# A change to a kernel

A Trainium2 kernel in raw Bass. Each change is traced through the code before it is run; then its result is given, and at the end why.

## The inputs

From the reference program:

~~~python
kernel_name = 'mk_hybrid_d1_jaxref_r8_a1f707'
~~~

The reference program's inputs, by name, type and shape:

~~~text
L0_attn_a_x: float32 [8, 512, 128]
L0_attn_a_Wq: float32 [128, 128]
L0_attn_a_Wk: float32 [128, 128]
L0_attn_a_Wv: float32 [128, 128]
L0_attn_a_g_scale: float32 []
L0_attn_b_Wq: float32 [128, 1024]
L0_attn_b_Wk: float32 [128, 1024]
L0_attn_b_Wv: float32 [128, 1024]
L0_attn_b_Wo: float32 [1024, 128]
L0_attn_b_rel_bias_table: float32 [32, 16]
L0_ffn_w_router: float32 [128, 8]
L0_ffn_w1: float32 [8, 128, 512]
L0_ffn_b1: float32 [8, 512]
L0_ffn_w2: float32 [8, 512, 128]
L0_ffn_b2: float32 [8, 128]
~~~

## The kernel

This version passes the check below. Parts that the changes do not touch are left out, as marked.

~~~python
import math
from contextlib import ExitStack
import numpy as np
import concourse.bass as bass
from concourse import mybir
F32 = mybir.dt.float32
F32R = mybir.dt.float32r
BF16 = mybir.dt.bfloat16
I32 = mybir.dt.int32
ALU = mybir.AluOpType
ACT = mybir.ActivationFunctionType
AX = mybir.AxisListType
P = 128
B, S, D = 8, 512, 128
TB = S // P
NT = B * TB
N_TOK = B * S
HEADS = 16
DA = D // HEADS
VW = 32
DH = 64
PAIRS = HEADS // 2
GROUPS = HEADS // 4
HID = 512
HC = HID // P
E_N, TOPK = 8, 2
CAP = int(1.5 * 4 * 256 * TOPK / E_N)
CT = CAP // P
N_SLOT = E_N * CAP
ROW = D + 2
LN_EPS = 1e-5
# ... lines 32 to 34 left out
REL = 1024
WREL = S + (TB - 1) * P
class Signal:
    BASE = 1
    made = []
    def __init__(self, sem, per, primed=True):
        self.sem, self.per, self.base = sem, per, self.BASE if primed else 0
        if primed:
            Signal.made.append(self)
    def at(self, b, k):
        return self.base + b * self.per + k
def prime(eng):
    while Signal.made:
        eng.sem_inc(Signal.made.pop().sem, Signal.BASE)
def wait(eng, signal, b, k):
    eng.wait_ge(signal.sem, signal.at(b, k))
class Chain:
    def __init__(self, eng, sem):
        self.eng, self.sem, self.n = eng, sem, 0
# ... lines 54 to 61 left out
class NormSignals:
    def __init__(self, sem, tag):
        self.step = Signal(sem(f"ln_step_{tag}"), 2 * TB)
        self.var = Signal(sem(f"ln_var_{tag}"), 1)
        self.rstd = Signal(sem(f"ln_rstd_{tag}"), 1)
        self.ready = Signal(sem(f"xn_ready_{tag}"), TB)
# ... lines 68 to 88 stand in the diff
                            ALU.pow).then_inc(sig.rstd.sem, 1)
class Router:
    STATS, MOMENTS, VAR, ROWS, TURNED = TB, 2 * TB, 2 * TB + 1, 3 * TB + 1, 3 * TB + 2
    TOP, SHIFTED = TURNED + 1, TURNED + 2
    FIRST, SECOND = SHIFTED + 1, SHIFTED + 7
    CHOSEN = SHIFTED + 12
    BEFORE = CHOSEN + 1 + TB
# ... lines 96 to 103 stand in the diff
            return own(name, [P, *lead, TB, E_N])
        self.stats, self.moments = own("ln_stats", [P, TB, 6]), own("ln_moments", [P, TB, 2])
        self.var, self.rstd = own("ln_vareps", [P, TB]), own("ln_r", [P, TB])
        self.rows = own("rows", [P, TOPK, TB, ROW])
        self.xT = own("xT", [D, S])
        self.w = own("w_router", [D, E_N])
        self.shifted, self.ex, self.ex2, self.eq, self.rank, self.chosen = [
            wide(n) for n in ("shifted", "ex", "ex2", "eq", "rank", "chosen")]
        self.oh, self.prod = wide("oh", TOPK), wide("prod", TOPK)
        self.over, self.place = wide("over"), wide("place")
        self.before = own("before", [P, TB + 1, E_N])
        self.rev, self.base = own("rev", [P, E_N]), own("base", [P, E_N])
        self.token_no = own("token_no", [P, NT, 1], I32)
        self.top, self.wm, self.tot, self.rtot = [own(n, [P, TB]) for n in ("top", "wm", "tot", "rtot")]
        self.m, self.addr = own("m", [P, TOPK, TB]), own("addr", [P, TOPK, TB])
        self.slot = own("slot", [P, TOPK, TB], I32)
        self.const, self.w_in = sem(f"r_const{f}"), sem(f"r_w_in{f}")
        self.step = Signal(sem(f"r_step{f}"), self.SLOTS)
        self.pow_done = Signal(sem(f"r_pow{f}"), 1)
        self.turn_ps, self.logit_ps, self.count_ps = [Signal(sem(f"r_{n}{f}"), 1) for n in ("turn", "logits", "counts")]
        self.ex_ready = Signal(sem(f"r_ex{f}"), 1)
# ... lines 125 to 130 stand in the diff
        return t.unsqueeze(1).to_broadcast([P, TB, E_N])
    def load(self, sp):
        sp.dma_start(self.w[:, :], self.g["w_router"]).then_inc(self.w_in, 16)
    def constants(self, pool):
        nc = self.nc
        nc.gpsimd.iota(self.rev[:, :], pattern=[[-1, E_N]], base=E_N, channel_multiplier=0,
                       allow_small_or_imprecise_dtypes=True).then_inc(self.const, 1)
        nc.gpsimd.iota(self.base[:, :], pattern=[[CAP, E_N]], base=0, channel_multiplier=0,
                       allow_small_or_imprecise_dtypes=True).then_inc(self.const, 1)
        nc.gpsimd.iota(self.token_no[:, :, :], pattern=[[P, NT], [0, 1]], base=0,
                       channel_multiplier=1).then_inc(self.const, 1)
# ... lines 142 to 148 stand in the diff
        dve.sem_inc(self.g["passed"], 1)
        for i in range(TB):
            V.bn_aggr(self.moments[:, i, :], self.stats[:, i, :]).then_inc(self.step.sem, 1)
        wait(dve, self.step, b, self.MOMENTS)
        V.tensor_scalar_add(self.var[:, :], self.moments[:, :, 1], LN_EPS).then_inc(self.step.sem, 1)
    def norm_rows(self, dve, b):
# ... lines 155 to 161 stand in the diff
        wait(dve, self.turn_ps, b, 1)
        self.nc.vector.tensor_copy(self.xT[:, :], turned).then_inc(self.step.sem, 1)
    def shift(self, dve, b, logits):
        V = self.nc.vector
        wait(dve, self.logit_ps, b, 1)
        V.tensor_reduce(self.top[:, :], logits, AX.X, ALU.max).then_inc(self.step.sem, 1)
        wait(dve, self.step, b, self.TOP)
        V.tensor_tensor(self.shifted[:, :, :], logits, self.per_tile(self.top[:, :]), ALU.subtract).then_inc(self.step.sem, 1)
    def pick(self, dve, b, k):
        V, step = self.nc.vector, self.step
        values, at = ((self.ex, self.FIRST), (self.ex2, self.SECOND))[k]
        if k == 0:
            wait(dve, self.ex_ready, b, 1)
        V.tensor_reduce(self.m[:, k, :], values[:, :, :], AX.X, ALU.max).then_inc(step.sem, 1)
        wait(dve, step, b, at)
        V.tensor_tensor(self.eq[:, :, :], values[:, :, :], self.per_tile(self.m[:, k, :]), ALU.is_equal).then_inc(step.sem, 1)
        wait(dve, step, b, at + 1)
        V.tensor_tensor(self.rank[:, :, :], self.eq[:, :, :], self.per_expert(self.rev[:, :]), ALU.mult).then_inc(step.sem, 1)
# ... lines 180 to 185 left out
        if k == 0:
            V.scalar_tensor_tensor(out=self.ex2[:, :, :], in0=self.oh[:, 0, :, :], scalar=-2.0, in1=self.ex[:, :, :],
                                   op0=ALU.mult, op1=ALU.add).then_inc(step.sem, 1)
            wait(dve, step, b, at + 5)
    def run_counts(self, dve, b):
        V, step = self.nc.vector, self.step
        V.tensor_tensor(self.chosen[:, :, :], self.oh[:, 0, :, :], self.oh[:, 1, :, :], ALU.add).then_inc(step.sem, 1)
        V.tensor_copy(self.before[:, 0, :], self.before[:, TB, :]).then_inc(step.sem, 1)
# ... lines 194 to 201 left out
        V, step = self.nc.vector, self.step
# ... lines 203 to 211 left out
        V, step = self.nc.vector, self.step
# ... lines 213 to 215 left out
    def address(self, dve, b):
        V, step = self.nc.vector, self.step
# ... lines 218 to 230 left out
    def turn(self, pe, b, turned, free):
        wait(pe, self.step, b, self.ROWS)
        free()
        for i in range(TB):
            last = self.nc.tensor.transpose(turned[:, i * P:(i + 1) * P], self.rows[:, 0, i, 0:D], self.g["ident"][:, :])
        last.then_inc(self.turn_ps.sem, 1)
    def logits(self, pe, b, out, free):
        wait(pe, self.step, b, self.TURNED)
        pe.wait_ge(self.w_in, 16)
        free()
        for i in range(TB):
            last = self.nc.tensor.matmul(out[:, i * E_N:(i + 1) * E_N], self.xT[:, i * P:(i + 1) * P], self.w[:, :],
                                         start=True, stop=True)
        last.then_inc(self.logit_ps.sem, 1)
    def counts(self, pe, b, out, free):
        wait(pe, self.step, b, self.BEFORE)
        free()
        self.nc.tensor.matmul(out, self.g["upper"][:, :], self.chosen[:, :, :].rearrange("p t e -> p (t e)"),
                              start=True, stop=False)
        self.nc.tensor.matmul(out, self.g["ones"][:, :], self.before[:, 0:TB, :].rearrange("p t e -> p (t e)"),
                              start=False, stop=True).then_inc(self.count_ps.sem, 1)
    def exps(self, act, b):
# ... lines 253 to 273 left out
def setup(nc, g, sem):
    ident, ident_low, upper = g["ident"], g["ones"], g["upper"]
# ... lines 276 to 278 left out
    blank, rows = g["blank"], g["rows"]
    with ExitStack() as mem:
        onehot = mem.enter_context(nc.sbuf_tensor("bucket_onehot", [BUCKETS, REL], F32))
        table = mem.enter_context(nc.sbuf_tensor("bias_table", [BUCKETS, HEADS], F32))
        rows_ps = mem.enter_context(nc.psum_tensor("bias_rows_ps", [HEADS, REL], F32))
        block = mem.enter_context(nc.Block())
# ... lines 285 to 295 left out
        def _(act):
            act.wait_ge(table_ps, 1)
            for q in range(2):
                nc.scalar.activation(rows[:, q * 512:q * 512 + 512], rows_ps[:, q * 512:q * 512 + 512],
                                     ACT.Copy, scale=-1.0).then_inc(table_sb, 1)
# ... lines 301 to 303 left out
        def _(pe):
            pe.wait_ge(table_in, 32)
            for q in range(2):
                last = nc.tensor.matmul(rows_ps[:, q * 512:q * 512 + 512], table[:, :],
                                        onehot[:, q * 512:q * 512 + 512], start=True, stop=True)
            last.then_inc(table_ps, 1)
# ... lines 310 to 324 left out
def attention_a(nc, g, sem):
    ctx = ExitStack()
    with ctx:
        def sb(name, shape, dt=F32):
            return ctx.enter_context(nc.sbuf_tensor(name, shape, dt))
# ... lines 330 to 336 stand in the diff
        xn_ready = Signal(sem("xn_ready_a"), TB)
        xn = sb("xn_a", [P, TB, D])
# ... lines 339 to 354 left out
        probs = [sb(f"probs_a{n}", [P, 4, 2 * S]) for n in range(2)]
# ... lines 356 to 363 left out
        o_ps = ps("o_ps", S)
# ... lines 365 to 375 left out
        v_ready = Signal(sem("v_ready"), GROUPS)
# ... lines 377 to 385 left out
        NCH = 32
# ... lines 387 to 390 left out
        p_ready = Signal(sem("p_ready"), NCH)
        av_done = Signal(sem("av_done"), 8)
# ... lines 393 to 395 left out
        res_done = Signal(sem("res_done_a"), 4)
        q_dram, k_dram = g["q_parts"], g["k_parts"]
        block = ctx.enter_context(nc.Block())
# ... lines 399 to 412 left out
                sp.sem_inc(g["passed_sp"], 1)
# ... lines 414 to 429 left out
                sp.sem_inc(g["passed_sp"], 1)
# ... lines 431 to 435 left out
                    sp.sem_inc(g["passed_sp"], 1)
# ... lines 437 to 605 left out
            def finish(b, grp):
                wait(dve, oT_ps, b, grp + 1)
                o_t = t_ps[:, :].rearrange("p (t h w) -> p t h w", t=TB, h=4)
                nc.vector.reciprocal(inv_sum[:, :, :], o_t[:, :, :, DA]).then_inc(on_step.sem, 1)
                wait(dve, on_step, b, 2 * grp + 1)
                nc.vector.tensor_tensor(o_norm[:, :, :, :], o_t[:, :, :, 0:DA],
                                        inv_sum[:, :, :].unsqueeze(3).to_broadcast([P, TB, 4, DA]),
                                        ALU.mult).then_inc(on_step.sem, 1)
                wait(dve, on_step, b, 2 * grp + 2)
                x_part = x_res[:, bass.ds(b * TB, TB), grp * 4 * DA:(grp + 1) * 4 * DA]
                nc.vector.tensor_tensor(x_part, x_part, o_norm[:, :, :, :].rearrange("p t h d -> p t (h d)"),
                                        ALU.add).then_inc(res_done.sem, 1)
# ... lines 618 to 687 left out
        def _(pe):
            pe.wait_ge(w_in, 48)
            for n in range(3):
                last = nc.tensor.transpose(t_ps[:, n * P:(n + 1) * P], w_raw[:, n, :], g["ident"][:, :])
# ... lines 692 to 700 left out
                        last = nc.tensor.transpose(aux_ps[:, i * P:(i + 1) * P], xn[:, i, :], g["ident"][:, :])
# ... lines 702 to 735 left out
            def values(b, q, n):
                grp, half = q // 2, q % 2
                if n == 0:
                    wait(pe, p_ready, b, 4 * q + 4)
                    if half == 0:
                        wait(pe, v_ready, b, grp + 1)
                        wait(pe, o_copied, b, grp)
                for hh in range(4):
                    last = nc.tensor.matmul(o_ps[hh * VW:(hh + 1) * VW, :],
                                            v_ext[:, half * 2 + n, grp * 4 + hh, :],
                                            probs[q % 2][:, hh, n * S:(n + 1) * S],
                                            start=(half == 0 and n == 0), stop=(half == 1 and n == 1),
                                            skip_group_check=True)
                if n == 1:
                    last.then_inc(av_done.sem, 1)
# ... lines 751 to 761 left out
            counts = aux_ps[:, S + TB * E_N:S + 2 * TB * E_N]
# ... lines 763 to 797 left out
def experts(nc, g, sem, f, target):
    ctx = ExitStack()
    with ctx:
        def sb(name, shape, dt=F32):
            return ctx.enter_context(nc.sbuf_tensor(f"{name}_f{f}", shape, dt))
        def ps(name, cols):
            return ctx.enter_context(nc.psum_tensor(f"{name}_f{f}", [P, cols], F32))
        two = range(2)
        w1, w2 = sb("w1", [D, E_N, HID]), sb("w2", [P, E_N, HC, D])
        loaded = [sem(f"e_loaded{f}_{e}") for e in range(E_N)]
        rows = sb("rows", [P, E_N, CT, ROW])
# ... lines 809 to 817 left out
        o_ps, ob_ready, og_ready, sent = (sem(f"{n}{f}") for n in ("o_ps", "ob_ready", "og_ready", "e_sent"))
        there = 16 * 3
        b1, b2 = g["e_b1"], g["e_b2"]
        block = ctx.enter_context(nc.Block())
        @block.sync
        def _(sp):
            src = g["slots"][f].rearrange("(e c p) w -> e p c w", e=E_N, p=P)
# ... lines 825 to 828 left out
            if f == 0:
# ... lines 830 to 834 left out
                for h in range(HEADS):
                    row = flat[h, P - 1:P - 1 + P * (REL - 1)].rearrange("(p r) -> p r", r=REL - 1)[:, 0:WREL]
                    sp.dma_start(wb["bias"][:, h, :], row).then_inc(wb["loaded"], 16)
        @block.tensor
        def _(pe):
            def turn(e):
                pe.wait_ge(loaded[e], there)
                if e >= 1:
                    pe.wait_ge(rT_ready, e)
                for c in range(CT):
                    last = nc.tensor.transpose(T_ps[:, c * P:(c + 1) * P], rows[:, e, c, 0:D], g["ident"][:, :])
                last.then_inc(rT_ps, 1)
# ... lines 847 to 855 left out
            for e in range(E_N):
# ... lines 857 to 861 left out
                for c in range(CT):
                    for m in range(HC):
                        last = nc.tensor.matmul(O_ps[e % 2][:, c * D:(c + 1) * D], hT[e % 2][:, m, c * P:(c + 1) * P],
# ... lines 865 to 882 left out
        def _(dve):
            for e in range(E_N):
                dve.wait_ge(o_ps, e + 1)
                if e >= 2:
                    dve.wait_ge(og_ready, e - 1)
                nc.vector.tensor_tensor(o_b[e % 2][:, :, :], O_ps[e % 2][:, 0:CT * D].rearrange("p (c d) -> p c d", d=D),
                                        b2[:, e, :].unsqueeze(1).to_broadcast([P, CT, D]), ALU.add).then_inc(ob_ready, 1)
                dve.wait_ge(loaded[e], there)
                dve.wait_ge(ob_ready, e + 1)
                nc.vector.tensor_tensor(o_g[:, e, :, :], o_b[e % 2][:, :, :],
                                        rows[:, e, :, D:D + 1].to_broadcast([P, CT, D]), ALU.mult).then_inc(og_ready, 1)
        @block.gpsimd
        def _(pool):
            for e in range(E_N):
# ... lines 897 to 899 left out
                for c in range(CT):
                    nc.gpsimd.indirect_dma_start(target, bass.IndirectOffsetOnAxis(ap=rows[:, e, c, ROW - 1:ROW].bitcast(I32), axis=0),
                                                 o_g[:, e, c, :], None, bounds_check=N_TOK - 1, oob_is_err=False,
                                                 compute_op=ALU.add).then_inc(sent, 16)
            pool.wait_ge(sent, 16 * CT * E_N)
def attention_b(nc, g, sem):
    ctx = ExitStack()
    with ctx:
        def sb(name, shape, dt=F32):
            return ctx.enter_context(nc.sbuf_tensor(name, shape, dt))
# ... lines 910 to 950 stand in the diff
        inv_in = Signal(sem("inv_in"), 32 * PAIRS, primed=False)
        ctx_ready = Signal(sem("ctx_ready"), PAIRS)
# ... lines 953 to 985 stand in the diff
                row = g["inv_rows"][n]
# ... lines 987 to 992 stand in the diff
                sp.sem_inc(g["passed_sp"], 1)
                for s in two:
                    sp.dma_start(inv_row[n % 2][own(s), :],
                                 row[s].rearrange("t p -> (t p)").unsqueeze(0).to_broadcast([DH, S])).then_inc(inv_in.sem, 16)
            def store_x(b):
# ... lines 998 to 1009 stand in the diff
            batch(0, False, True)
            for b in range(1, B - 1):
# ... lines 1012 to 1014 left out
            sp.wait_ge(x_out, 16 * B)
        @block.gpsimd
# ... lines 1017 to 1037 left out
        def _(pe):
            pe.wait_ge(g["wb"]["loaded"], 16 * (4 + HEADS))
            def rows_T(b):
                wait(pe, ln.ready, b, TB)
                since(pe, qk_ready, b, 0)
                for i in range(TB):
                    last = nc.tensor.transpose(m_ps[:, i * P:(i + 1) * P], xn[:, i, :], g["ident"][:, :])
                last.then_inc(xT_ps.sem, 1)
            def make_v(b, m):
                if m == 0:
                    wait(pe, xT_ready, b, 1)
# ... lines 1049 to 1056 stand in the diff
            def project(b, n, part):
                if part == 1:
                    wait(pe, qk_ready, b, 2 * n + 1)
# ... lines 1060 to 1069 stand in the diff
                n, i = k // TB, k % TB
                if i == 0:
                    wait(pe, qk_ready, b, 2 * n + 2)
                since(pe, low_ready, b, 2 * k - 2)
                for s in two:
# ... lines 1075 to 1110 stand in the diff
                if (d, part) == X_AT:
                    rows_T(b)
# ... lines 1113 to 1119 stand in the diff
                at = laps(b, s, more)
                for part in two:
                    for e, d in at:
                        if 0 <= d < ND:
# ... lines 1124 to 1146 stand in the diff
                for d in range(FIRST, LAST):
                    step(b, d, True, b - 1)
            for d in range(FIRST, LAST):
# ... lines 1150 to 1156 stand in the diff
                since(act, qk_ps, b, 0)
                wait(act, xT_ps, b, 1)
                nc.scalar.activation(xT[:, :], m_ps[:, :], ACT.Copy).then_inc(xT_ready.sem, 1)
# ... lines 1160 to 1166 stand in the diff
                if part == 0:
                    since(act, s_ready, b, 4 * n - 4)
# ... lines 1169 to 1185 stand in the diff
                if (d, part) == X_AT:
                    copy_xT(b)
                elif (d, part) in V_AT:
                    copy_v(b, V_AT[d, part])
                elif pair_of(d) is not None:
                    copy_qk(b, pair_of(d), part)
            def step(b, s, more, routed=None):
# ... lines 1193 to 1200 stand in the diff
                                exps(e, 2 * d, 0)
                    for e, d in at:
# ... lines 1203 to 1205 left out
                    for e, d in at:
                        if 0 <= d < ND:
# ... lines 1208 to 1212 left out
            for d in range(LEAD, LAST):
                step(0, d, d >= FIRST)
            for b in range(1, B - 1):
                for d in range(FIRST, LAST):
                    step(b, d, True, b - 1)
            for d in range(FIRST, LAST):
                step(B - 1, d, False, B - 2)
            r.exps(act, B - 1)
# ... lines 1221 to 1228 stand in the diff
                for i in range(TB):
                    nc.vector.bn_aggr(lnb["moments"][:, i, :], lnb["stats"][:, i, :]).then_inc(ln.step.sem, 1)
                wait(dve, ln.step, b, 2 * TB)
                nc.vector.tensor_scalar_add(lnb["var"][:, :], lnb["moments"][:, :, 1], LN_EPS).then_inc(ln.var.sem, 1)
            def norm_rows(b):
# ... lines 1234 to 1256 stand in the diff
                wait(dve, inv_ready, b, n + 1)
                nc.vector.transpose(inv_turned[n % 2][:, :], inv_pad[n % 2][:, :]).then_inc(inv_done.sem, 1)
            def finish(b, n):
# ... lines 1260 to 1271 stand in the diff
                    r.norm_stats(dve, b)
                    r.norm_moments(dve, b)
                if d == ROUTE["rows"]:
                    r.norm_rows(dve, b)
                if d == ROUTE["copy"]:
                    r.copy_turned(dve, b, turned)
                if d == ROUTE["shift"]:
                    r.shift(dve, b, tiles(logits))
                if d == ROUTE["pick"]:
                    for k in range(TOPK):
                        r.pick(dve, b, k)
                if d == ROUTE["runs"]:
                    r.run_counts(dve, b)
                    r.weigh(dve, b)
                if d == ROUTE["take"]:
                    r.take_counts(dve, b, tiles(counts))
                if d == ROUTE["address"]:
                    r.address(dve, b)
# ... lines 1290 to 1320 stand in the diff
            dve.wait_ge(g["wb"]["loaded"], 16 * (4 + HEADS))
# ... lines 1322 to 1328 stand in the diff
                for d in range(FIRST, LAST):
                    step(b, d, True, b - 1)
            for d in range(FIRST, LAST):
                step(B - 1, d, False, B - 2)
            for d in R_STEPS:
                routing(B - 1, d)
def build(nc, g):
    ctx = ExitStack()
    with ctx:
        def sem(name):
# ... lines 1339 to 1345 stand in the diff
        g["neg_half"] = sb("neg_half", [P, NT])
        g["e_b1"] = sb("e_b1", [P, E_N, HC])
        g["e_b2"] = sb("e_b2", [P, E_N, D])
        g["scratch"] = sb("const_flag", [P, 1])
        g["consts_ready"] = sem("consts_ready")
        g["passed"] = sem("passed")
        g["passed_sp"] = sem("passed_sp")
# ... lines 1353 to 1355 left out
        g["k_parts"] = nc.dram_tensor("k_parts", (3, DA, HEADS, S), BF16, kind="Internal").ap()
        g["inv_rows"] = nc.dram_tensor("inv_rows", (PAIRS, 2, TB, P), F32, kind="Internal").ap()
# ... lines 1358 to 1363 stand in the diff
            attention_a(nc, g, sem)
        with ExitStack() as late:
            def hold(name, shape):
                return late.enter_context(nc.sbuf_tensor(name, shape, F32))
            g["wb"] = dict(wq=hold("wq", [D, HEADS * DH]), wk=hold("wk", [D, HEADS * DH]), wv=hold("wv", [D, HEADS * DH]),
                           wo=hold("wo", [P, PAIRS, D]), bias=hold("bias", [P, HEADS, WREL]), loaded=sem("wb_in"))
            experts(nc, g, sem, 0, g["x_mid"])
# ... lines 1371 to 1402 left out
~~~

## The check

Each version is built for the chip and then run in the instruction-level simulator with its race detector on. The run must end, and the outputs must be finite and agree with the reference within bounds. A version can fail by a data race, a semaphore race, a deadlock, NaN or inf, wrong values, a read of memory that it has not written, or a refusal by the build. The simulator fills memory that was never written with NaN and refuses most reads of bytes that still belong to an earlier tile. The race detector takes semaphore waits and drains, with what follows from them, as order. Queue order serves between TensorE's matmuls and transposes, except in the row-tile case below; on another engine it does not order a compute instruction's write after an earlier compute instruction's read, whatever the distance. It also counts as data races, when nothing orders them, two engines on one PSUM bank and 32-partition quadrant, reads included; two matmuls from different row tiles of one tiling mode into one bank and quadrant; and two Pool instructions in which different Q7 cores both read or both write the same 16 partitions, the cores being counted from each operand's start partition. A wait on an engine's compute instruction covers its earlier compute instructions. Most reads of SBUF or PSUM bytes last written under another tensor's name are refused, padding included.

## Change 1, to the kernel above

~~~diff
--- before.py
+++ after.py
@@ -68,21 +68,6 @@
 def norm_buffers(sb, tag):
     return dict(stats=sb(f"ln_stats_{tag}", [P, TB, 6]), moments=sb(f"ln_moments_{tag}", [P, TB, 2]),
                 var=sb(f"ln_vareps_{tag}", [P, TB]), rstd=sb(f"ln_r_{tag}", [P, TB]))
-def norm_vector(nc, dve, g, sig, buf, b, out_of, free_out):
-    x_res = g["x_res"]
-    for i in range(TB):
-        nc.vector.bn_stats(buf["stats"][:, i, :], x_res[:, b * TB + i, :]).then_inc(sig.step.sem, 1)
-    wait(dve, sig.step, b, TB)
-    dve.sem_inc(g["passed"], 1)
-    for i in range(TB):
-        nc.vector.bn_aggr(buf["moments"][:, i, :], buf["stats"][:, i, :]).then_inc(sig.step.sem, 1)
-    wait(dve, sig.step, b, 2 * TB)
-    nc.vector.tensor_scalar_add(buf["var"][:, :], buf["moments"][:, :, 1], LN_EPS).then_inc(sig.var.sem, 1)
-    free_out()
-    wait(dve, sig.rstd, b, 1)
-    for i in range(TB):
-        nc.vector.tensor_scalar(out_of(i), x_res[:, b * TB + i, :], buf["moments"][:, i, 0:1],
-                                buf["rstd"][:, i:i + 1], ALU.subtract, ALU.mult).then_inc(sig.ready.sem, 1)
 def norm_pool(nc, pool, g, sig, buf, b):
     wait(pool, sig.var, b, 1)
     nc.gpsimd.tensor_tensor(buf["rstd"][:, :], buf["var"][:, :], g["neg_half"][:, 0:TB],
@@ -96,8 +81,8 @@
     GATES, TOKENS = BEFORE + 3, BEFORE + 4
     OVER, PLACE = BEFORE + 5, BEFORE + 6
     SLOTS = BEFORE + 10
-    def __init__(self, nc, g, sb, sem, f):
-        self.nc, self.g, self.f = nc, g, f
+    def __init__(self, nc, g, sb, sem, f, x, held):
+        self.nc, self.g, self.f, self.x, self.held = nc, g, f, x, held
         def own(name, shape, dt=F32):
             return sb(f"{name}_r{f}", shape, dt)
         def wide(name, *lead):
@@ -125,6 +110,8 @@
         self.copied = Signal(sem(f"r_copied{f}"), 1)
         self.scattered = Signal(sem(f"r_scattered{f}"), 16 * TOPK * TB, primed=False)
         self.rows_free = Signal(sem(f"r_rows_free{f}"), 1)
+    def x_tile(self, b, i):
+        return self.x[:, (b % self.held) * TB + i, :]
     def per_tile(self, t):
         return t.unsqueeze(2).to_broadcast([P, TB, E_N])
     def per_expert(self, t):
@@ -142,7 +129,7 @@
         nc.gpsimd.memset(self.before[:, TB, :], 0.0).then_inc(self.const, 1)
     def norm_stats(self, dve, b):
         for i in range(TB):
-            self.nc.vector.bn_stats(self.stats[:, i, :], self.g["x_res"][:, b * TB + i, :]).then_inc(self.step.sem, 1)
+            self.nc.vector.bn_stats(self.stats[:, i, :], self.x_tile(b, i)).then_inc(self.step.sem, 1)
     def norm_moments(self, dve, b):
         V = self.nc.vector
         wait(dve, self.step, b, self.STATS)
@@ -155,7 +142,7 @@
         wait(dve, self.pow_done, b, 1)
         wait(dve, self.rows_free, b, 0)
         for i in range(TB):
-            self.nc.vector.tensor_scalar(self.rows[:, 0, i, 0:D], self.g["x_res"][:, b * TB + i, :],
+            self.nc.vector.tensor_scalar(self.rows[:, 0, i, 0:D], self.x_tile(b, i),
                                          self.moments[:, i, 0:1], self.rstd[:, i:i + 1],
                                          ALU.subtract, ALU.mult).then_inc(self.step.sem, 1)
     def copy_turned(self, dve, b, turned):
@@ -330,7 +317,7 @@
         def ps(name, cols):
             return ctx.enter_context(nc.psum_tensor(name, [P, cols], F32))
         x_res = g["x_res"]
-        r = Router(nc, g, sb, sem, 0)
+        r = Router(nc, g, sb, sem, 0, x_res, B)
         stats, moments = sb("ln_stats_a", [P, NT, 6]), sb("ln_moments_a", [P, NT, 2])
         var, rstd = sb("ln_vareps_a", [P, NT]), sb("ln_r_a", [P, NT])
         ln_step, ln_var, ln_rstd = sem("ln_step_a"), sem("ln_var_a"), sem("ln_rstd_a")
@@ -910,41 +897,47 @@
         def ps(name, cols):
             return ctx.enter_context(nc.psum_tensor(name, [P, cols], F32))
         two = range(2)
+        HELD, RING, BLK = 3, 4, 32
+        NB = S // BLK
         ln = NormSignals(sem, "b")
         lnb = norm_buffers(sb, "b")
-        x_res = g["x_res"]
+        x_ring = sb("x_ring", [P, HELD * TB, D])
         xn = sb("xn_b", [P, TB, D])
         xT = sb("xT_b", [D, S])
         wq, wk, wv, wo, bias = (g["wb"][name] for name in ("wq", "wk", "wv", "wo", "bias"))
         v = sb("v_b", [P, TB, HEADS * DH])
         qT = [sb(f"qT{n}", [P, S]) for n in two]
         kT = [sb(f"kT{n}", [P, S]) for n in two]
-        biased = [[sb(f"biased{m}{s}", [P, S]) for s in two] for m in two]
+        tile = [[sb(f"tile{m}{s}", [P, S]) for s in two] for m in range(RING)]
         inv_pad = [sb(f"inv_pad{n}", [P, 32]) for n in two]
         inv_turned = [sb(f"inv_turned{n}", [P, 32]) for n in two]
         low = [sb(f"low{n}", [P, 2, TB]) for n in two]
-        probs = [sb(f"probs_b{n}", [P, 2, TB, S]) for n in two]
         sums = [sb(f"sums{n}", [P, 2, TB]) for n in two]
         inv_row = [sb(f"inv_row{n}", [P, S]) for n in two]
-        pT = [[sb(f"pT{m}{s}", [P, S]) for s in two] for m in range(TB)]
+        pT = [sb(f"pT{n}", [P, TB, S]) for n in two]
+        blocks = [sb(f"blocks{n}", [P, NB, TB, BLK]) for n in two]
+        crossed = [sb(f"crossed{n}", [P, TB, P // BLK, TB, BLK]) for n in two]
         ctxT = sb("ctxT", [P, PAIRS, S])
         s_ps = [[ps(f"s_ps{m}{s}", S) for s in two] for m in two]
-        p_ps = [ps(f"p_ps{s}", S) for s in two]
+        p_ps = ps("p_ps", S)
+        r_ps = ps("r_ps", S)
         o_ps = ps("o_psb", S)
         m_ps = ps("m_ps", S)
         NS = PAIRS * TB
-        x_in = [sem(f"x_in{n}") for n in range(2)]
+        x_in = [sem(f"x_in{n}") for n in range(HELD)]
         x_out = sem("x_out")
-        r = Router(nc, g, sb, sem, 1)
+        r = Router(nc, g, sb, sem, 1, x_ring, HELD)
         xT_ps, xT_ready = Signal(sem("xT_ps_b"), 1), Signal(sem("xT_ready_b"), 1)
         v_ps, v_ready = Signal(sem("v_ps_b"), 2 * TB), Signal(sem("v_ready_b"), 2 * TB)
         qk_ps, qk_ready = Signal(sem("qk_ps_b"), 2 * PAIRS), Signal(sem("qk_ready_b"), 2 * PAIRS)
         s_ready = Signal(sem("s_ready_b"), NS)
         low_ready = Signal(sem("low_ready"), 2 * NS)
         p_ready = Signal(sem("p_ready_b"), 2 * NS)
-        pT_ps = Signal(sem("pT_ps"), 2 * NS)
-        pT_ready = [Signal(sem(f"pT_ready{s}"), NS) for s in two]
-        av_done = Signal(sem("av_done_b"), NS)
+        pT_ps, pT_ready = Signal(sem("pT_ps"), NS), Signal(sem("pT_ready"), NS)
+        blocked = Signal(sem("blocked"), NS)
+        crossed_in = [sem(f"crossed_in{n}") for n in two]
+        CROSS = 16 * TB * (P // BLK)
+        av_done = Signal(sem("av_done_b"), PAIRS)
         pad_clear = sem("pad_clear")
         inv_ready, inv_done = Signal(sem("inv_ready"), PAIRS), Signal(sem("inv_done"), PAIRS)
         inv_out = Signal(sem("inv_out"), 64 * PAIRS, primed=False)
@@ -953,33 +946,53 @@
         y_done, res_done = Signal(sem("y_done_b"), 1), Signal(sem("res_done_b"), 1)
         block = ctx.enter_context(nc.Block())
         ND = NS // 2
-        LEAD, FIRST, LAST = -2, 3, 19
+        LEAD, FIRST, LAST = -2, 4, 20
         X_AT = (-2, 0)
         V_AT = {(-2, 1): 0, (0, 0): 1, (0, 1): 2, (2, 0): 3, (4, 0): 4, (6, 0): 5, (8, 0): 6, (10, 0): 7}
-        Y_AT = (2 + ND, 1)
+        Y_AT = (3 + ND, 1)
         def pair_of(d):
             n = (d + 1) // 2
             return n if d % 2 == 1 and 0 <= n < PAIRS else None
         def laps(b, s, more):
             return [(b, s)] + ([(b + 1, s - ND)] if more else [])
-        turned, logits, counts = m_ps[:, :], m_ps[:, 0:TB * E_N], m_ps[:, TB * E_N:2 * TB * E_N]
+        turned, logits, counts = r_ps[:, :], r_ps[:, 0:TB * E_N], r_ps[:, TB * E_N:2 * TB * E_N]
         def tiles(t):
             return t.rearrange("p (t e) -> p t e", e=E_N)
-        ROUTE = dict(stats=19, rows=21, turn=(22, 1), copy=22, logits=(24, 1), shift=24,
-                     exps=25, pick=25, runs=27, counts=(28, 1), take=28, address=29)
-        R_STEPS = range(19, 30)
+        ROUTE = dict(stats=20, rows=22, turn=(23, 1), copy=23, logits=(24, 1), shift=24,
+                     exps=25, pick=26, runs=28, counts=(29, 1), take=29, address=30)
+        R_STEPS = range(20, 31)
         def since(eng, signal, b, k):
             if not (isinstance(b, int) and b == 0 and k <= 0):
                 wait(eng, signal, b, k)
         def own(s):
             return slice(s * DH, (s + 1) * DH)
+        def crossings(b, n):
+            return CROSS * ((b * PAIRS + n) // 2 + 1)
+        def x_tiles(b):
+            return x_ring[:, (b % HELD) * TB:(b % HELD + 1) * TB, :]
         @block.sync
         def _(sp):
             prime(sp)
             x_mid = g["x_mid"].rearrange("(t p) d -> p t d", p=P)
-            sp.dma_start(x_res[:, 0:TB, :], x_mid[:, 0:TB, :]).then_inc(x_in[0], 16)
-            sp.dma_start(x_res[:, TB:NT, :], x_mid[:, TB:NT, :]).then_inc(x_in[1], 16)
+            def load_x(b):
+                if b >= HELD:
+                    wait(sp, r.step, b - HELD, r.ROWS)
+                    sp.wait_ge(x_out, 16 * (b - HELD + 1))
+                    sp.sem_inc(g["passed_sp"], 1)
+                sp.dma_start(x_tiles(b), x_mid[:, b * TB:(b + 1) * TB, :]).then_inc(x_in[b % HELD], 16)
+            for b in range(HELD):
+                load_x(b)
             r.load(sp)
+            def cross(b, n):
+                wait(sp, blocked, b, TB * (n + 1))
+                since(sp, av_done, b, n - 1)
+                sp.sem_inc(g["passed_sp"], 1)
+                src = blocks[n % 2][:, :, :, :].rearrange("p (c m) i j -> p c m (i j)", m=P // BLK)
+                dst = crossed[n % 2][:, :, :, :, :].rearrange("p c a i j -> p c a (i j)")
+                for a in range(P // BLK):
+                    for m in range(P // BLK):
+                        sp.dma_start(dst[m * BLK:(m + 1) * BLK, :, a, :],
+                                     src[a * BLK:(a + 1) * BLK, :, m, :]).then_inc(crossed_in[n % 2], 16)
             def inverse_rows(b, n):
                 wait(sp, inv_done, b, n + 1)
                 sp.sem_inc(g["passed_sp"], 1)
@@ -987,6 +1000,7 @@
                 for k in range(4):
                     sp.dma_start(row.rearrange("s t (k j) -> (s t) k j", k=4)[:, k, :],
                                  inv_turned[n % 2][32 * k:32 * k + 2 * TB, :]).then_inc(inv_out.sem, 16)
+                cross(b, n)
                 wait(sp, inv_out, b, 64 * (n + 1))
                 sp.sem_inc(g["passed_sp"], 1)
                 since(sp, ctx_ready, b, n - 1)
@@ -998,12 +1012,14 @@
                 wait(sp, res_done, b, 1)
                 sp.sem_inc(g["passed_sp"], 1)
                 sp.dma_start(g["out"].rearrange("b (t p) d -> b p t d", p=P)[bass.ds(b, 1), :, :, :].rearrange("o p t d -> (o p) t d"),
-                             x_res[:, bass.ds(b * TB, TB), :]).then_inc(x_out, 16)
+                             x_tiles(b)).then_inc(x_out, 16)
             def batch(b, before, more):
                 for n in range(1, PAIRS):
                     inverse_rows(b, n)
                     if n == 2 and before:
                         store_x(b - 1)
+                    if n == 3 and before and b + 2 < B:
+                        load_x(b + 2)
                 if more:
                     inverse_rows(b + 1, 0)
             inverse_rows(0, 0)
@@ -1049,8 +1065,6 @@
                 else:
                     wait(pe, qk_ready, b, {1: 2, 3: 4, 4: 6, 5: 8, 6: 10, 7: 12}.get(m, 2))
                     wait(pe, v_ready, b, m)
-                    if m == 4:
-                        wait(pe, res_done, 0, b)
                 i, half = m % TB, m // TB
                 nc.tensor.matmul(m_ps[:, :], xT[:, i * P:(i + 1) * P], wv[:, half * S:(half + 1) * S],
                                  start=True, stop=True).then_inc(v_ps.sem, 1)
@@ -1060,10 +1074,6 @@
                 else:
                     wait(pe, v_ready, b, {0: 1, 1: 3, 2: 4, 3: 5, 4: 6, 5: 7, 6: 8, 7: 8}[n])
                     since(pe, qk_ready, b, 2 * n)
-                    if n == 2:
-                        wait(pe, res_done, 0, b)
-                    if n in (4, 5, 7) and not (isinstance(b, int) and b == 0):
-                        wait(pe, r.step, b - 1, {4: r.TURNED, 5: r.SHIFTED, 7: r.PLACE}[n])
                 nc.tensor.matmul(m_ps[:, :], (wq, wk)[part][:, n * P:(n + 1) * P], xT[:, :],
                                  start=True, stop=True).then_inc(qk_ps.sem, 1)
             def scores(b, k):
@@ -1075,36 +1085,34 @@
                     last = nc.tensor.matmul(s_ps[k % 2][s][:, :], qT[n % 2][own(s), i * P:(i + 1) * P],
                                             kT[n % 2][own(s), :], start=True, stop=True)
                 last.then_inc(s_ready.sem, 1)
-            def turn(b, t):
-                n, kt = t // TB, t % TB
-                if kt == 0:
-                    wait(pe, p_ready, b, 8 * n + 8)
-                for s in two:
-                    since(pe, pT_ready[s], b, t)
-                    for i in range(TB):
-                        last = nc.tensor.transpose(p_ps[s][:, i * P:(i + 1) * P],
-                                                   probs[n % 2][:, s, i, kt * P:(kt + 1) * P], g["ident"][:, :])
-                    last.then_inc(pT_ps.sem, 1)
-            def values(b, t):
-                n, kt = t // TB, t % TB
-                if kt == 0:
-                    since(pe, ctx_ready, b, n)
-                    if n % TB == 0:
-                        wait(pe, v_ready, b, n + TB)
-                for s in two:
-                    wait(pe, pT_ready[s], b, t + 1)
-                for s in two:
-                    h = 2 * n + s
-                    last = nc.tensor.matmul(o_ps[own(s), :], v[:, kt, h * DH:(h + 1) * DH], pT[t % TB][s][:, :],
-                                            start=(kt == 0), stop=(kt == TB - 1), skip_group_check=True)
+            def turn(b, k):
+                wait(pe, p_ready, b, 2 * k + 1)
+                since(pe, pT_ready, b, k)
+                for kt in range(TB):
+                    last = nc.tensor.transpose(p_ps[:, kt * P:(kt + 1) * P],
+                                               tile[k % RING][0][:, kt * P:(kt + 1) * P], g["ident"][:, :])
+                last.then_inc(pT_ps.sem, 1)
+            def values(b, n):
+                since(pe, ctx_ready, b, n)
+                if n % TB == 0:
+                    wait(pe, v_ready, b, n + TB)
+                wait(pe, pT_ready, b, TB * (n + 1))
+                pe.wait_ge(crossed_in[n % 2], crossings(b, n))
+                for kt in range(TB):
+                    moved = (pT[n % 2][:, kt, :].rearrange("p (i a j) -> p i a j", i=TB, j=BLK),
+                             crossed[n % 2][:, kt, :, :, :].rearrange("p a i j -> p i a j"))
+                    for s in two:
+                        h = 2 * n + s
+                        last = nc.tensor.matmul(o_ps[own(s), :], v[:, kt, h * DH:(h + 1) * DH], moved[s],
+                                                start=(kt == 0), stop=(kt == TB - 1), skip_group_check=True)
                 last.then_inc(av_done.sem, 1)
-            def output(b, more):
+            def output(b):
                 wait(pe, ctx_ready, b, PAIRS)
-                if more:
-                    wait(pe, v_ready, b + 1, 4)
+                if b >= 1:
+                    wait(pe, r.step, b - 1, r.PLACE)
                 for i in range(TB):
                     for n in range(PAIRS):
-                        last = nc.tensor.matmul(m_ps[:, i * D:(i + 1) * D], ctxT[:, n, i * P:(i + 1) * P], wo[:, n, :],
+                        last = nc.tensor.matmul(r_ps[:, i * D:(i + 1) * D], ctxT[:, n, i * P:(i + 1) * P], wo[:, n, :],
                                                 start=(n == 0), stop=(n == PAIRS - 1))
                 last.then_inc(y_done.sem, 1)
             def extra(b, d, part, more):
@@ -1113,7 +1121,7 @@
                 elif (d, part) in V_AT:
                     make_v(b, V_AT[d, part])
                 elif (d, part) == Y_AT:
-                    output(b, more)
+                    output(b)
                 elif pair_of(d) is not None:
                     project(b, pair_of(d), part)
             def step(b, s, more, routed=None):
@@ -1124,23 +1132,22 @@
                             scores(e, 2 * d + part)
                 for part in two:
                     for e, d in at:
-                        if 0 <= d - 2 < ND:
-                            turn(e, 2 * (d - 2) + part)
+                        if 0 <= d - 1 < ND:
+                            turn(e, 2 * (d - 1) + part)
                     for e, d in at:
                         extra(e, d, part, more)
                     if routed is not None:
-                        routing(routed, s + ND, part, True)
+                        routing(routed, s + ND, part)
                 for e, d in at:
-                    if d % 2 == 1 and 0 <= d - 3 < ND:
-                        for kt in range(TB):
-                            values(e, 2 * (d - 3) + kt)
-            def routing(b, d, part, busy):
+                    if d % 2 == 0 and 0 <= d - 4 < ND:
+                        values(e, d // 2 - 2)
+            def routing(b, d, part):
                 if (d, part) == ROUTE["turn"]:
-                    r.turn(pe, b, turned, lambda: wait(pe, v_ready, b + 1, 6) if busy else None)
+                    r.turn(pe, b, turned, lambda: wait(pe, res_done, b, 1))
                 elif (d, part) == ROUTE["logits"]:
-                    r.logits(pe, b, logits, lambda: wait(pe, v_ready, b + 1, 7) if busy else None)
+                    r.logits(pe, b, logits, lambda: None)
                 elif (d, part) == ROUTE["counts"]:
-                    r.counts(pe, b, counts, lambda: wait(pe, qk_ready, b + 1, 14) if busy else None)
+                    r.counts(pe, b, counts, lambda: None)
             for d in range(LEAD, LAST):
                 step(0, d, d >= FIRST)
             for b in range(1, B - 1):
@@ -1150,7 +1157,7 @@
                 step(B - 1, d, False, B - 2)
             for d in R_STEPS:
                 for part in two:
-                    routing(B - 1, d, part, False)
+                    routing(B - 1, d, part)
         @block.scalar
         def _(act):
             def copy_xT(b):
@@ -1160,7 +1167,7 @@
             def copy_v(b, m):
                 i, half = m % TB, m // TB
                 if i == 0:
-                    since(act, av_done, b, -NS // 2 if half == 0 else 0)
+                    since(act, av_done, b, -PAIRS // 2 if half == 0 else 0)
                 wait(act, v_ps, b, m + 1)
                 nc.scalar.activation(v[:, i, half * S:(half + 1) * S], m_ps[:, :], ACT.Copy).then_inc(v_ready.sem, 1)
             def copy_qk(b, n, part):
@@ -1169,17 +1176,19 @@
                 wait(act, qk_ps, b, 2 * n + part + 1)
                 nc.scalar.activation((qT, kT)[part][n % 2][:, :], m_ps[:, :], ACT.Copy,
                                      scale=(-1.0 / math.sqrt(DH), 1.0)[part]).then_inc(qk_ready.sem, 1)
-            def copy_pT(b, t):
-                since(act, av_done, b, t - 3)
-                wait(act, pT_ps, b, 2 * t + 1)
-                nc.scalar.activation(pT[t % TB][0][:, :], p_ps[0][:, :], ACT.Copy).then_inc(pT_ready[0].sem, 1)
+            def copy_pT(b, k):
+                n, i = k // TB, k % TB
+                if i == 0:
+                    since(act, av_done, b, n - 1)
+                wait(act, pT_ps, b, k + 1)
+                nc.scalar.activation(pT[n % 2][:, :, i * P:(i + 1) * P], p_ps[:, :].rearrange("p (c q) -> p c q", c=TB),
+                                     ACT.Copy).then_inc(pT_ready.sem, 1)
             def exps(b, k, s):
                 n, i = k // TB, k % TB
                 if i == 0 and s == 0:
-                    since(act, pT_ps, b, 8 * n - 8)
                     since(act, inv_ready, b, n - 1)
                 wait(act, low_ready, b, 2 * k + s + 1)
-                nc.scalar.activation(probs[n % 2][:, s, i, :], biased[k % 2][s][:, :], ACT.Exp,
+                nc.scalar.activation(tile[k % RING][s][:, :], tile[k % RING][s][:, :], ACT.Exp,
                                      bias=low[n % 2][:, s, i:i + 1], scale=-1.0,
                                      accum_out=sums[n % 2][:, s, i:i + 1]).then_inc(p_ready.sem, 1)
             def extra(b, d, part):
@@ -1193,8 +1202,8 @@
                 at = laps(b, s, more)
                 for part in two:
                     for e, d in at:
-                        if 0 <= d - 2 < ND:
-                            copy_pT(e, 2 * (d - 2) + part)
+                        if 0 <= d - 1 < ND:
+                            copy_pT(e, 2 * (d - 1) + part)
                     if part == 0:
                         for e, d in at:
                             if 0 <= d < ND:
@@ -1221,8 +1230,9 @@
         @block.vector
         def _(dve):
             def norm_stats(b):
+                dve.wait_ge(x_in[b % HELD], 16 * (b // HELD + 1))
                 for i in range(TB):
-                    nc.vector.bn_stats(lnb["stats"][:, i, :], x_res[:, b * TB + i, :]).then_inc(ln.step.sem, 1)
+                    nc.vector.bn_stats(lnb["stats"][:, i, :], x_tiles(b)[:, i, :]).then_inc(ln.step.sem, 1)
             def norm_moments(b):
                 wait(dve, ln.step, b, TB)
                 dve.sem_inc(g["passed"], 1)
@@ -1234,23 +1244,25 @@
                 wait(dve, xT_ps, 0, b)
                 wait(dve, ln.rstd, b, 1)
                 for i in range(TB):
-                    nc.vector.tensor_scalar(xn[:, i, :], x_res[:, b * TB + i, :], lnb["moments"][:, i, 0:1],
+                    nc.vector.tensor_scalar(xn[:, i, :], x_tiles(b)[:, i, :], lnb["moments"][:, i, 0:1],
                                             lnb["rstd"][:, i:i + 1], ALU.subtract, ALU.mult).then_inc(ln.ready.sem, 1)
             def lowest(b, k, s):
                 n, i = k // TB, k % TB
                 h, off = 2 * n + s, (TB - 1 - i) * P
-                since(dve, p_ready, b, 2 * k - 3 + s)
+                since(dve, (pT_ps, blocked)[s], b, k - RING + 1)
                 if s == 0:
                     wait(dve, s_ready, b, k + 1)
                 dve.sem_inc(g["passed"], 1)
-                nc.vector.tensor_tensor_reduce(out=biased[k % 2][s][:, :], in0=s_ps[k % 2][s][:, :],
+                nc.vector.tensor_tensor_reduce(out=tile[k % RING][s][:, :], in0=s_ps[k % 2][s][:, :],
                                                in1=bias[:, h, off:off + S], scale=1.0, scalar=3.0e38,
                                                op0=ALU.add, op1=ALU.min,
                                                accum_out=low[n % 2][:, s, i:i + 1]).then_inc(low_ready.sem, 1)
-            def copy_pT(b, t):
-                since(dve, av_done, b, t - 3)
-                wait(dve, pT_ps, b, 2 * t + 2)
-                nc.vector.tensor_copy(pT[t % TB][1][:, :], p_ps[1][:, :]).then_inc(pT_ready[1].sem, 1)
+            def block(b, k):
+                n, i = k // TB, k % TB
+                if i == 0 and b * PAIRS + n >= 2:
+                    dve.wait_ge(crossed_in[n % 2], crossings(b, n) - CROSS)
+                wait(dve, p_ready, b, 2 * k + 2)
+                nc.vector.transpose(blocks[n % 2][:, :, i, :], tile[k % RING][1][:, :]).then_inc(blocked.sem, 1)
             def invert(b, n):
                 wait(dve, p_ready, b, 8 * n + 8)
                 nc.vector.reciprocal(inv_pad[n % 2][:, 0:2 * TB], sums[n % 2][:, :, :].rearrange("p s t -> p (s t)")).then_inc(inv_ready.sem, 1)
@@ -1260,12 +1272,12 @@
                 wait(dve, inv_in, b, 32 * (n + 1))
                 if n == 0:
                     wait(dve, y_done, 0, b)
-                wait(dve, av_done, b, 4 * n + 4)
+                wait(dve, av_done, b, n + 1)
                 nc.vector.tensor_tensor(ctxT[:, n, :], o_ps[:, :], inv_row[n % 2][:, :], ALU.mult).then_inc(ctx_ready.sem, 1)
             def residual(b):
                 wait(dve, y_done, b, 1)
-                x_b = x_res[:, bass.ds(b * TB, TB), :]
-                nc.vector.tensor_tensor(x_b, x_b, m_ps[:, :].rearrange("p (t d) -> p t d", d=D), ALU.add).then_inc(res_done.sem, 1)
+                x_b = x_tiles(b)
+                nc.vector.tensor_tensor(x_b, x_b, r_ps[:, :].rearrange("p (t d) -> p t d", d=D), ALU.add).then_inc(res_done.sem, 1)
             def routing(b, d):
                 if d == ROUTE["stats"]:
                     wait(dve, res_done, b, 1)
@@ -1290,31 +1302,30 @@
             def step(b, s, more, routed=None):
                 at = laps(b, s, more)
                 for e, d in at:
-                    if 4 <= d < 4 + ND and d % 2 == 0:
-                        finish(e, d // 2 - 2)
+                    if 5 <= d < 5 + ND and d % 2 == 1:
+                        finish(e, (d - 5) // 2)
                 for part in two:
                     for e, d in at:
                         if 0 <= d < ND:
                             for s_ in two:
                                 lowest(e, 2 * d + part, s_)
                     for e, d in at:
-                        if 0 <= d - 2 < ND:
-                            copy_pT(e, 2 * (d - 2) + part)
+                        if 0 <= d - 1 < ND:
+                            block(e, 2 * (d - 1) + part)
                     for e, d in at:
                         if part == 0 and 2 <= d < 2 + ND and d % 2 == 0:
                             invert(e, d // 2 - 1)
                 for e, d in at:
                     if d == LAST - 1:
                         residual(e)
-                    if more and d == 11:
+                    if more and d == 10:
                         norm_stats(b + 1)
                         norm_moments(b + 1)
-                    if more and d == 13:
+                    if more and d == 12:
                         norm_rows(b + 1)
                 if routed is not None:
                     routing(routed, s + ND)
             dve.wait_ge(pad_clear, 2)
-            dve.wait_ge(x_in[0], 16)
             norm_stats(0)
             norm_moments(0)
             norm_rows(0)
@@ -1322,7 +1333,6 @@
             dve.wait_ge(r.const, 4)
             for d in range(LEAD, FIRST):
                 step(0, d, False)
-            dve.wait_ge(x_in[1], 16)
             for d in range(FIRST, LAST):
                 step(0, d, True)
             for b in range(1, B - 1):
@@ -1339,7 +1349,6 @@
             return ctx.enter_context(nc.semaphore(name))
         def sb(name, shape, dt=F32):
             return ctx.enter_context(nc.sbuf_tensor(name, shape, dt))
-        g["x_res"] = sb("x_res", [P, NT, D])
         g["ident"] = sb("ident", [P, P])
         g["ones"] = sb("ones_sq", [P, P])
         g["upper"] = sb("upper", [P, P])
@@ -1358,6 +1367,7 @@
         g["slots"] = [nc.dram_tensor(f"slots{f}", (N_SLOT, ROW), F32, kind="Internal").ap() for f in range(2)]
         g["x_mid"] = nc.dram_tensor("x_mid", (N_TOK, D), F32, kind="Internal").ap()
         with ExitStack() as early:
+            g["x_res"] = early.enter_context(nc.sbuf_tensor("x_res", [P, NT, D], F32))
             g["blank"] = early.enter_context(nc.sbuf_tensor("blank_rows", [P, CT, ROW], F32))
             g["rows"] = early.enter_context(nc.sbuf_tensor("bias_rows", [HEADS, REL], F32))
             setup(nc, g, sem)
~~~

### Trace

1. Hunks in diff order.
- `norm_vector` goes.
- `Router` takes `x` and `held`. `x_tile` indexes `(b % held) * TB + i`, and `attention_a` passes `x_res, B`.
- `attention_b` gets `x_ring` (12 tiles), `tile` (4x2), `pT` (2), `blocks` (2), `crossed` (2), one `p_ps` and a new `r_ps`. It drops `biased`, `probs` and the second `p_ps`.
- Semaphores: `x_in` x3, one `pT_ready`, `blocked`, `crossed_in` x2; `pT_ps` is per NS and `av_done` per PAIRS.
- FIRST/LAST become 4/20, and Y_AT and ROUTE move.
- SP gains `load_x` and `cross`.
- PE gets new `turn`, `values`, `output`; several `m_ps` waits go.
- ACT gets new `copy_pT` and in-place `exps`.
- DVE gets `block`, a later `finish` and earlier norms.
- `x_res` moves into `early`.

2. Space. Old: x_res 16 + biased 8 + probs 32 + pT 16 = 72 KiB. New: x_ring 6 + tile 16 + pT 16 + blocks 16 + crossed 16 = 70 KiB. `attention_b` shrinks. PSUM: s_ps 4, p_ps, r_ps, o_ps, m_ps make exactly 8 banks of 2 KiB.

3. Does the block route give the right layout? DVE transposes 32x32 blocks in place in the grid, as the Trainium skill's VectorE page says. So `blocks[32a+r, c', i, j] = tile[32a+j, 32c'+r]`. With c' = 4c+m, `cross` puts this at `crossed[32m+r, c, a, i, j]`. Key 128c+32m+r sits at partition 32m+r of kt=c. The moving pattern `p i a j` walks query 128i+32a+j. That matches the `pT` columns `(i a j)`. Head 0: `p_ps[:, kt*P+q]` goes to `pT[:, kt, i*P+q]`. Values are right.

4. Operands. Each `cross` DMA is [32,4,128] on both sides, with partitions only in dim 0. The moving operand has three free dims and 512 elements; output is one bank. The stream transpose writes [P,16,32] from [P,512]: equal counts, fp32, SBUF. Whether the builder wants equal shapes is not printed, and the Trainium skill does not say. This stays as a build risk.

5. `tile` reuse. `lowest(k, 0)` waits `pT_ps` at k-3, which is `turn(k-4)`, its last reader. `lowest(k, 1)` waits `blocked` at k-3, which is `block(k-4)`. k=4 waits for 1; k=31 waits for 28; b=1, k=0 waits for 32-3=29, i.e. k=28 of batch 0, same slot. Does losing the `p_ready` wait expose `low`? `low` repeats after 8 values of k, and `turn(k-4)` had `p_ready` 2(k-4)+1, which covers `exps(k-8)`. `block(k-4)` had 2(k-4)+2. Ordered.

6. `pT`/`crossed` reuse. `copy_pT` at i=0 and `cross(n)` both wait `av_done` n-1, so `values(n-2)` is done. At b+1, n=0 the value is 8(b+1)-1, which is pair 6 of b, the right parity. `values(n)` waits `pT_ready` 4(n+1) and `crossed_in`.

7. `crossed_in` counts. 16 DMAs of 16 give 256 = CROSS. `crossings(0,0)`=256, `(0,2)`=512, `(1,0)`=1280: even pairs number 5 by then, 5*256. Could the next group's increments meet an earlier wait? `cross(n+2)` needs `av_done` n+1, after PE passed its wait, and `blocked` 4(n+3), after DVE passed `crossings - CROSS`. No mixing. The same DVE wait frees `blocks[n%2]`.

8. `p_ps` has one bank: `turn(k)` waits `pT_ready` k, and `copy_pT(k)` waits `pT_ps` k+1. PE and ACT alternate, and DVE no longer reads it.

9. `r_ps`. `output(b)` waits `r.step` PLACE of b-1, past the read of `counts`. `residual` waits `y_done`. Routing's `turn` waits `res_done` b. `logits` waits TURNED, after the copy out. `counts` waits BEFORE, past SHIFTED. The empty lambdas are therefore covered inside `Router`.

10. `m_ps` after removed waits. Order: xT, v0, qk0, v1, v2, qk1, v3, qk2, v4, qk3, v5, qk4 and on. v4 keeps `qk_ready` 6 and `v_ready` 4; pair 3 keeps `v_ready` 5; the next xT waits all 16 `qk_ready`. The removed `res_done` and `r.step` waits guarded tenants that now live in `r_ps`. Closed.

11. `x_ring`. In batch 1 after n=3, `load_x(3)` waits ROWS of batch 0 and `x_out` 16; `store_x(0)` was issued after n=2. In batch 5 `load_x(7)` waits ROWS of 4 and `x_out` 80, five stores. `norm_stats(7)` waits `x_in[1]` at 16*3: loads 1, 4, 7. DVE reads before ROWS are covered by the `r.step` increments. Each bn_stats reads loaded bytes of `x_ring`. Batch 6 loads nothing.

12. Deadlock, by step d. PE: scores 2d, 2d+1; turn 2d-2, 2d-1; at even d, `values(d/2-2)`. DVE: `finish((d-5)/2)`, lowest, block 2d-2.., invert at 2n+2. `block(4n)` at d=2n+1 needs `cross(n-2)`, whose `blocked` count is met at 2n-2. `values(n)` at 2n+4 needs `cross(n)`, whose `blocked` comes at 2n+2; `finish(n)` follows at 2n+5. `values(7)` at 18, `finish(7)` at 19, `output` at 19 part 1, `residual` at the end of 19. SP reaches `load_x(b+2)` after `inverse_rows(b,3)` (d=8), while ROWS of b-1 comes at s=22-16=6. No cycle.

13. `v` reuse: half 0 waits `av_done` at 8b-4 (pairs 0-3 read), half 1 at 8b. `values(0)` at d=4 follows v3 at d=2; `values(4)` at 12 follows v7 at 10.

14. Later `finish`, same `inv_turned`? `finish(n-2)` runs at 2n+1, before `invert(n)` at 2n+2, and its `inv_in` wait follows SP's wait on `inv_out`. Covered. `o_ps`: `values(n)` waits `ctx_ready` n, so `finish(n-1)` has read the bank.

15. Pool program. Its lines are left out. DVE `norm_rows(b+1)` at s=12 now precedes `weigh` at s=28-16=12. If Pool waited for `weigh` before `norm_pool`, a hang would follow; nothing printed shows that. The shown `norm_pool` needs only `ln_var`, raised at s=10.

16. `x_res` under `early`: the printed readers are in `attention_a`, and `attention_b` has all its printed uses replaced. The store to `x_mid` is in left-out lines. Callers of `norm_vector`, if any, are also not printed.

17. Weighing. No certain fault was found. The riskiest new access is the PE read of `crossed[n % 2]`, closed by `pe.wait_ge(crossed_in[n % 2], crossings(b, n))`, with its rewrite closed by `since(sp, av_done, b, n - 1)`. Residual doubt lies in the builder's view of the transpose shapes and in Pool order. The forecast is a pass.

Verdict before the run: it passes the check (chance of passing: 77 in 100).

### Result

The version failed with a semaphore race.

~~~text
SemaphoreRace: SP (I-5458) increments semaphore 215:inv_in from 32 to 48 and is not ordered after DVE (I-14024)'s wait for it >= 32, which can be met by SP (I-5429) (incremented it to 16), SP (I-5430) (incremented it to 32) and also by SP (I-5430) (incremented it to 32) and this update: on hardware the wait may pass after either.
~~~

## Trying a fix

`inv_in` is not primed, so DVE's wait for 32 is `finish(0, 0)`. It counts the two row loads of `inverse_rows(0, 0)`; the raise from 32 to 48 is the first load of `inverse_rows(0, 1)`. SP issues that after `inv_done` 2, from `invert(0, 1)` at d=4. Change 1 moved `finish(0, 0)` from d=4, ahead of that invert, to d=5, behind it. The other guard, `since(sp, ctx_ready, b, n - 1)`, covers only `finish(n - 2)` and is skipped at n=1. Every pair repeats the slip. The load for pair n must follow `finish(n - 1)`, which is `ctx_ready` n, also across batches. Raising the printed count supplies this and keeps the later `finish`. `crossed_in`, `x_in`, `x_out` and `inv_out` already order each new increment.

~~~diff
--- before.py
+++ after.py
@@ -1004,5 +1004,5 @@
                 wait(sp, inv_out, b, 64 * (n + 1))
                 sp.sem_inc(g["passed_sp"], 1)
-                since(sp, ctx_ready, b, n - 1)
+                since(sp, ctx_ready, b, n)
                 sp.sem_inc(g["passed_sp"], 1)
                 for s in two:
~~~

SP now raises `inv_in` for pair n only after DVE passed `finish(n - 1)`. The new risk is a cycle. `finish(n - 1)` at d=2n+3 needs `values(n - 1)` at 2n+2, hence cross and row loads of pair n-1, all issued earlier; cross(n) also precedes the new wait. For n=0 of the next batch, `finish(b, 7)` at 19 likewise needs nothing later from SP. No space or count changes. A second hidden fault in left-out lines remains possible. Chance of passing: 86 in 100.

The patched version passed the check.

The run confirms that raising the wait to `ctx_ready` n cures the race; the patched version was not run on a chip. "The load for pair n must follow `finish(n - 1)`" is too strong: an SP wait for the earlier pairs' `inv_in` increments before the new loads would also serve, beside the old `ctx_ready` wait, which still guards the reuse of `inv_row`. The patch gives up the overlap of pair n's row loads with `finish(n - 1)`, though `inv_row` has two buffers.

## Why change 1 failed

The rule is that of the message: a DMA increment that a wait did not count must be ordered after that wait or after the increments it counted. The Trainium skill's DMA page backs it: increments of DMAs sharing a semaphore can fill a count before the earlier data lands. A chip could therefore multiply by stale `inv_row` bytes. Before the change, queue order on DVE put `finish` of one pair ahead of the next pair's `invert`, so `inv_done` carried the order to SP.

The trace in hindsight. Step 14 stopped short at "its `inv_in` wait follows SP's wait on `inv_out`. Covered." It compared `finish(n-2)` at 2n+1 with `invert(n)` at 2n+2, which settles reuse of `inv_turned`. It never asked which increments can meet the `inv_in` wait. The neighbouring pair was the one to test: `finish(n-1)` now runs at 2n+3.

It was assumed that moving `finish` later cost no order on SP. Step 12 already listed `finish(n)` at 2n+5 and `invert` at 2n+2. With `since(sp, ctx_ready, b, n - 1)`, those figures show that two pairs' DMAs can be outstanding on `inv_in`. Step 7 asked exactly this question of `crossed_in` and answered it correctly, but it was not repeated for the older semaphore. Step 17 then found no certain fault.

To carry over. When a consumer's wait moves later in a software pipeline, recheck every DMA semaphore it waits on, unchanged ones included. The next group of increments must still be ordered after that wait or after the increments it counts, or the groups need alternate semaphores.
